# A change to a kernel

A Trainium2 kernel in raw Bass. Each change is traced through the code before it is run; then its result is given, and at the end why.

## The inputs

From the reference program:

~~~python
kernel_name = 'mk_adj_preln_d1_adj_r2_53883b'
_drawn_inputs = setup_inputs
def setup_inputs(seed: int=0):
    np.random.seed(seed)
    _w = jnp.asarray
    def _rec_inputs():
        import jax
        import jax.numpy as jnp
        _gk = jax.random.key(seed)
        x = 8.953e-05 + 1 * jax.random.normal(jax.random.fold_in(_gk, 1), (5000, 64), jnp.float32)
        _w = (1.0 + jnp.arange(5000, dtype=jnp.float32)) ** (-0.5)
        _w = _w / _w.mean()
        _pij = jnp.clip(0.0032 * _w[:, None] * _w[None, :], 0.0, 1.0)
        _a = jax.random.uniform(jax.random.fold_in(_gk, 2), (5000, 5000)) < _pij
        _a = jnp.logical_or(_a, jnp.eye(5000, dtype=bool))
        _af = _a.astype(jnp.float32)
        _af = _af * jax.random.uniform(jax.random.fold_in(_gk, 3), (5000, 5000), jnp.float32, 0.05, 1)
        adj = _af
        return (x, adj)
    x, adj = _rec_inputs()
    def _L0_gnn_setup():
        import jax, jax.numpy as jnp
        import numpy as np
        N = 5000
        F = 64
        H = 64
        EPS = 1e-07
        key = jax.random.key(seed)
        k1, k2, k3, k4, k5 = jax.random.split(key, 5)
        x = jax.random.normal(k1, (N, F), dtype=jnp.float32)
        adj_matrix = jax.random.uniform(k2, (N, N), dtype=jnp.float32)
        num_neighbors = jax.random.uniform(k3, (N,), dtype=jnp.float32)
        fc_w = jax.random.normal(k4, (H, 2 * F), dtype=jnp.float32) / np.sqrt(2 * F)
        fc_b = jax.random.normal(k5, (H,), dtype=jnp.float32) * 0.01
        return {'x': x, 'adj_matrix': adj_matrix, 'num_neighbors': num_neighbors, 'fc_w': fc_w, 'fc_b': fc_b}
    _L0_gnn_all = _L0_gnn_setup()
    _L0_gnn_in = {k: v for k, v in _L0_gnn_all.items() if k in ('num_neighbors', 'fc_w', 'fc_b')}
    del _L0_gnn_all
    return {'x': x, 'adj': adj, 'L0_gnn_num_neighbors': _L0_gnn_in['num_neighbors'], 'L0_gnn_fc_w': _L0_gnn_in['fc_w'], 'L0_gnn_fc_b': _L0_gnn_in['fc_b']}
def setup_inputs(seed=0):
    import zlib
    import numpy as np
    out = dict(_drawn_inputs(seed))
    spreads = {}
    factors = {}
    for name, (base, spread) in spreads.items():
        noise = np.random.default_rng([zlib.crc32(name.encode()), seed]).standard_normal(out[name].shape)
        drawn = base * np.exp(spread * noise) if base else spread * noise
        out[name] = jnp.asarray(drawn.astype(out[name].dtype))
    for name, factor in factors.items():
        out[name] = (out[name] * factor).astype(out[name].dtype)
    return out
~~~

## The kernel

This version passes the check below.

~~~python
from contextlib import ExitStack
import numpy as np
import concourse.bass as bass
from concourse import mybir
ALU = mybir.AluOpType
ACT = mybir.ActivationFunctionType
F32 = mybir.dt.float32
F32R = mybir.dt.float32r
AX_X = mybir.AxisListType.X
P = 128
BANK = 512
BANK_TILES = BANK // P
RAW = 6
SPLITS = RAW - 1
HALVES = 3
PEEL = (9, 15, 9)
ROUND = 8
LN_EPS = 1e-5
DIV_EPS = 1e-7
def gnn_layer(nc, x, adj_t, num_neighbors, fc_t, fc_b, out):
    N, F = x.shape
    CH = N // P
    REM = N - CH * P
    TILES = CH + 1
    assert 0 < REM <= 32 and TILES % ROUND == 0 and all((CH - k) % RAW == 0 for k in PEEL) and 2 * F == P
    GROUPS = [(0, 16, 0), (16, 16, 4), (32, 8, 2)]
    G = len(GROUPS)
    assert sum(g[1] for g in GROUPS) == TILES
    WIDE = GROUPS[0][1] * P
    ROUNDS = TILES // ROUND
    SUMS_AT = HALVES - 1
    TRANSPOSE_AT = {1 + 2 * r: r for r in range(ROUNDS)}
    HT_AT = {c + HALVES: r for c, r in TRANSPOSE_AT.items()}
    SELF_AT = {c + 2: r for c, r in TRANSPOSE_AT.items()}
    SELF_OUT_AT = {c + HALVES: r for c, r in SELF_AT.items()}
    NEIGHBOR_AT = [{}, {5: 0, 9: 1}, {2: 2, 3: 3}]
    FINISH_AT = [{c + HALVES: r for c, r in k.items()} for k in NEIGHBOR_AT]
    def cols(g):
        t0, tiles, _ = GROUPS[g]
        return t0 * P, min(N, (t0 + tiles) * P) - t0 * P
    def banks(g):
        w = cols(g)[1]
        return [(GROUPS[g][2] + b, b * BANK, min(BANK, w - b * BANK)) for b in range(-(-w // BANK))]
    def split_index(q, s):
        return q * SPLITS + s
    def half_slot(s):
        return s % HALVES
    def half_slot_free(n, s):
        last = [s - d for d in range(1, RAW + 1) if (s - d) % RAW != SPLITS and half_slot((s - d) % RAW) == half_slot(s)][0]
        return n + (last - s) + 1
    with ExitStack() as ctx:
        def sb(name, shape, dt=F32):
            return ctx.enter_context(nc.sbuf_tensor(name, shape, dt))
        def sem(name):
            return ctx.enter_context(nc.semaphore(name))
        raw = [sb(f"raw{s}", [P, WIDE]) for s in range(RAW)]
        hi = [sb(f"hi{s}", [P, WIDE], F32R) for s in range(HALVES)]
        lo = [sb(f"lo{s}", [P, WIDE], F32R) for s in range(HALVES)]
        adj_rem = sb("adj_rem", [REM, WIDE])
        x_sb = sb("x_sb", [P, TILES, F])
        h_sb = sb("h_sb", [P, TILES, F])
        square = sb("square", [P, TILES, F])
        self_sb = sb("self_sb", [P, TILES, F])
        h_parts = sb("h_parts", [P, TILES, 2, F], F32R)
        w_split = [sb(f"w_split{s}", [P, 2 * F], F32R) for s in range(SPLITS)]
        w_plain = sb("w_plain", [P, 2 * F])
        w_rem = sb("w_rem", [REM, 2 * F])
        ht = [sb(f"ht{i}", [F + 1, ROUND * P]) for i in range(2)]
        sums = sb("sums", [P, WIDE])
        prod = sb("prod", [P, ROUND * F])
        w_self = sb("w_self", [F + 1, F])
        w_nbr = sb("w_nbr", [2 * F, F])
        nn = sb("nn", [P, TILES])
        rnn = sb("rnn", [P, TILES])
        ident = sb("ident", [P, P])
        mean = sb("mean", [P, TILES])
        var = sb("var", [P, TILES])
        std = sb("std", [P, TILES])
        rstd = sb("rstd", [P, TILES])
        psum = [ctx.enter_context(nc.psum_tensor(f"bank{b}", [P, BANK], F32)) for b in range(8)]
        T_BANKS, S_BANK, Y_BANK = (2, 3), 0, [1, 1, 0, 1, 0]
        x_cleared = sem("x_cleared")
        x_loaded = [sem("x_loaded_first"), sem("x_loaded_rest")]
        nn_cleared = sem("nn_cleared")
        nn_loaded = sem("nn_loaded")
        weights_loaded = sem("weights_loaded")
        raw_loaded = [sem(f"raw_loaded{s}") for s in range(RAW)]
        rem_loaded = sem("rem_loaded")
        ln_dve = sem("ln_dve")
        ln_act = sem("ln_act")
        ident_cleared = sem("ident_cleared")
        ident_ready = sem("ident_ready")
        ones_ready = sem("ones_ready")
        h_hi_done = sem("h_hi_done")
        h_lo_done = sem("h_lo_done")
        plain_cleared = sem("plain_cleared")
        rem_ready = sem("rem_ready")
        staged = sem("staged")
        hi_done = sem("hi_done")
        lo_done = sem("lo_done")
        pe_done = sem("pe_done")
        rem_done = sem("rem_done")
        ht_transposed = sem("ht_transposed")
        ht_copied = sem("ht_copied")
        self_summed = sem("self_summed")
        self_copied = sem("self_copied")
        sums_copied = sem("sums_copied")
        y_ready = sem("y_ready")
        combine = sem("combine")
        out_ready = sem("out_ready")
        stored = sem("stored")
        rnn_chain = sem("rnn_chain")
        table_loaded = sem("table_loaded")
        LN_OPS = 8
        PARTS = [(0, ROUND), (ROUND, TILES)]
        x_main = x[0:CH * P, :].rearrange("(p t) f -> p t f", t=CH)
        nn_main = num_neighbors[0:CH * P].rearrange("(p t) -> p t", t=CH)
        nn_rem = num_neighbors[CH * P:N].rearrange("(p t) -> p t", t=1)
        out_main = out[0:CH * P, :].rearrange("(p t) f -> p t f", t=CH)
        bias_row = fc_b.rearrange("(a f) -> a f", a=1)
        def bcast(v):
            return v.unsqueeze(2).to_broadcast([P, v.shape[1], F])
        def steps(eng, g, step, between=None):
            for c in range(PEEL[g]):
                n = g * CH + c
                step(c, n, n // RAW, n % RAW)
                if between is not None:
                    between(c)
            with eng.Fori(0, (CH - PEEL[g]) // RAW) as it:
                for j in range(RAW):
                    c0 = PEEL[g] + j
                    n0 = g * CH + c0
                    step(it * RAW + c0, it * RAW + n0, it + n0 // RAW, n0 % RAW)
        def started(n, back):
            return not isinstance(n, int) or n >= back
        block = ctx.enter_context(nc.Block())
        @block.sync
        def _(sp):
            def load(g):
                c0, w = cols(g)
                def step(c, n, q, s):
                    if started(n, RAW):
                        if s < SPLITS:
                            sp.wait_ge(lo_done, split_index(q - 1, s) + 1)
                        else:
                            sp.wait_ge(pe_done, n - RAW + 1)
                    k0 = c * P
                    sp.dma_start(raw[s][:, 0:w], adj_t[bass.ds(k0, P), c0:c0 + w]).then_inc(raw_loaded[s], 16)
                return step
            def load_rem(g):
                c0, w = cols(g)
                if g:
                    sp.wait_ge(rem_done, g)
                sp.dma_start(adj_rem[:, 0:w], adj_t[CH * P:N, c0:c0 + w]).then_inc(rem_loaded, 16)
            def store(t0, t1):
                n_rows = min(t1, CH) - t0
                sp.dma_start(out_main[:, t0:t0 + n_rows, :], self_sb[:, t0:t0 + n_rows, :]).then_inc(stored, 16)
            sp.dma_start(x_sb[:, 0:ROUND, :], x_main[:, 0:ROUND, :]).then_inc(x_loaded[0], 16)
            sp.dma_start(x_sb[:, ROUND:CH, :], x_main[:, ROUND:CH, :]).then_inc(x_loaded[1], 16)
            sp.wait_ge(x_cleared, 1)
            sp.dma_start(x_sb[0:REM, CH, :], x[CH * P:N, :]).then_inc(x_loaded[1], 16)
            for g in range(G):
                steps(sp, g, load(g), lambda c, g=g: load_rem(g) if c == PEEL[g] - 1 else None)
                if g:
                    t0, tiles, _ = GROUPS[g - 1]
                    sp.wait_ge(out_ready, (t0 + tiles) // ROUND)
                    store(t0, t0 + tiles)
            t0, tiles, _ = GROUPS[G - 1]
            sp.wait_ge(out_ready, TILES // ROUND)
            store(t0, t0 + tiles)
            sp.dma_start(out[CH * P:N, :], self_sb[0:REM, CH, :]).then_inc(stored, 16)
            sp.wait_ge(stored, 16 * (G + 1))
        @block.gpsimd
        def _(pool):
            nc.gpsimd.memset(ident[:], 0.0).then_inc(ident_cleared, 1)
            pool.wait_ge(ident_cleared, 1)
            nc.gpsimd.affine_select(out=ident[:], in_=ident[:], compare_op=ALU.not_equal, fill=1.0, base=0,
                                    pattern=[[-1, P]], channel_multiplier=1).then_inc(ident_ready, 1)
            pool.wait_ge(plain_cleared, 2)
            pool.wait_ge(h_hi_done, 1)
            pool.wait_ge(h_lo_done, 1)
            def step(c, n, q, s):
                if started(n, RAW):
                    pool.wait_ge(pe_done, n - RAW + 1)
                if s < SPLITS:
                    nc.gpsimd.tensor_copy(w_split[s][:].rearrange("p (a b f) -> p a b f", a=1, b=2),
                                          h_parts[:, bass.ds(c, 1), :, :]).then_inc(staged, 1)
                else:
                    nc.gpsimd.tensor_copy(w_plain[:, 0:F].rearrange("p (a f) -> p a f", a=1),
                                          h_sb[:, bass.ds(c, 1), :]).then_inc(staged, 1)
            def rest_of_h(c):
                if c == ROUND - 1:
                    pool.wait_ge(h_hi_done, 2)
                    pool.wait_ge(h_lo_done, 2)
                    nc.gpsimd.tensor_copy(w_rem[:, 0:F], h_sb[0:REM, CH, :]).then_inc(rem_ready, 1)
            for g in range(G):
                steps(pool, g, step, rest_of_h if g == 0 else None)
        @block.scalar
        def _(act):
            act.wait_ge(nn_cleared, 1)
            nc.scalar.activation(std[:, 0:1], nn[:, 0:1], ACT.Sqrt).then_inc(table_loaded, 1)
            act.wait_ge(table_loaded, 1)
            act.dma_start(nn[:, 0:CH], nn_main).then_inc(nn_loaded, 16)
            act.dma_start(nn[0:REM, CH:TILES], nn_rem).then_inc(nn_loaded, 16)
            act.dma_start(w_self[0:F, :], fc_t[0:F, :]).then_inc(weights_loaded, 16)
            act.dma_start(w_self[F:F + 1, :], bias_row).then_inc(weights_loaded, 16)
            act.dma_start(w_nbr[0:F, :], fc_t[F:2 * F, :]).then_inc(weights_loaded, 16)
            act.dma_start(w_nbr[F:2 * F, :], fc_t[F:2 * F, :]).then_inc(weights_loaded, 16)
            def high(g):
                w = cols(g)[1]
                def step(c, n, q, s):
                    if s == SPLITS:
                        return
                    act.wait_ge(raw_loaded[s], 16 * q + 16)
                    free = half_slot_free(n, s)
                    if not isinstance(free, int) or free > 0:
                        act.wait_ge(pe_done, free)
                    nc.scalar.activation(hi[half_slot(s)][:, 0:w], raw[s][:, 0:w], ACT.Copy).then_inc(hi_done, 1)
                return step
            def ln_square(part):
                t0, t1 = PARTS[part]
                act.wait_ge(ln_dve, LN_OPS * part + 3)
                nc.scalar.activation(square[:, t0:t1, :], h_sb[:, t0:t1, :], ACT.Square).then_inc(ln_act, 1)
            def ln_std(part):
                t0, t1 = PARTS[part]
                act.wait_ge(ln_dve, LN_OPS * part + 5)
                nc.scalar.activation(std[:, t0:t1], var[:, t0:t1], ACT.Sqrt).then_inc(ln_act, 1)
            def split_h(part):
                t0, t1 = PARTS[part]
                act.wait_ge(ln_dve, LN_OPS * (part + 1))
                nc.scalar.activation(h_parts[:, t0:t1, 0, :], h_sb[:, t0:t1, :], ACT.Copy).then_inc(h_hi_done, 1)
            def copy_ht(r):
                for i, b in enumerate(T_BANKS):
                    act.wait_ge(ht_transposed, 2 * r + i + 1)
                    if r >= 2 and i == 0:
                        act.wait_ge(self_summed, r - 1)
                    nc.scalar.activation(ht[r % 2][0:F, i * BANK:(i + 1) * BANK], psum[b][0:F, :],
                                         ACT.Copy).then_inc(ht_copied, 1)
            def copy_sums(g):
                act.wait_ge(rem_done, g + 1)
                if g:
                    act.wait_ge(y_ready, (GROUPS[g - 1][0] + GROUPS[g - 1][1]) // ROUND)
                for b, c0, w in banks(g):
                    nc.scalar.activation(sums[:, c0:c0 + w], psum[b][:, 0:w], ACT.Copy).then_inc(sums_copied, 1)
            ln_square(0)
            ln_std(0)
            split_h(0)
            for g in range(G):
                def between(c, g=g):
                    if g == 0 and 1 <= c <= 3:
                        (ln_square, ln_std, split_h)[c - 1](1)
                    if g and c == SUMS_AT:
                        copy_sums(g - 1)
                    if g == 1 and c in HT_AT:
                        copy_ht(HT_AT[c])
                steps(act, g, high(g), between)
            copy_sums(G - 1)
        @block.vector
        def _(dve):
            nc.vector.memset(x_sb[:, CH, :], 0.0).then_inc(x_cleared, 1)
            nc.vector.memset(nn[:], 1.0).then_inc(nn_cleared, 1)
            for i in range(2):
                nc.vector.memset(ht[i][F:F + 1, :], 1.0).then_inc(ones_ready, 1)
            nc.vector.memset(w_plain[:], 0.0).then_inc(plain_cleared, 1)
            nc.vector.memset(w_rem[:], 0.0).then_inc(plain_cleared, 1)
            def low(g):
                w = cols(g)[1]
                def step(c, n, q, s):
                    if s == SPLITS:
                        return
                    dve.wait_ge(hi_done, split_index(q, s) + 1)
                    i = half_slot(s)
                    nc.vector.tensor_tensor(lo[i][:, 0:w], raw[s][:, 0:w], hi[i][:, 0:w].bitcast(F32),
                                            ALU.subtract).then_inc(lo_done, 1)
                return step
            def invert_neighbors():
                dve.wait_ge(nn_loaded, 32)
                nc.vector.tensor_scalar(nn[:], nn[:], DIV_EPS, None, ALU.add).then_inc(rnn_chain, 1)
                dve.wait_ge(rnn_chain, 1)
                nc.vector.reciprocal(rnn[:], nn[:]).then_inc(rnn_chain, 1)
            def center(part):
                t0, t1 = PARTS[part]
                if part:
                    dve.wait_ge(x_loaded[1], 32)
                else:
                    dve.wait_ge(x_loaded[0], 16)
                nc.vector.tensor_reduce(mean[:, t0:t1], x_sb[:, t0:t1, :], AX_X, ALU.add).then_inc(ln_dve, 1)
                dve.wait_ge(ln_dve, LN_OPS * part + 1)
                nc.vector.tensor_scalar(mean[:, t0:t1], mean[:, t0:t1], 1.0 / F, None, ALU.mult).then_inc(ln_dve, 1)
                dve.wait_ge(ln_dve, LN_OPS * part + 2)
                nc.vector.tensor_tensor(h_sb[:, t0:t1, :], x_sb[:, t0:t1, :], bcast(mean[:, t0:t1]),
                                        ALU.subtract).then_inc(ln_dve, 1)
            def variance(part):
                t0, t1 = PARTS[part]
                dve.wait_ge(ln_act, 2 * part + 1)
                nc.vector.tensor_reduce(var[:, t0:t1], square[:, t0:t1, :], AX_X, ALU.add).then_inc(ln_dve, 1)
                dve.wait_ge(ln_dve, LN_OPS * part + 4)
                nc.vector.tensor_scalar(var[:, t0:t1], var[:, t0:t1], 1.0 / F, LN_EPS, ALU.mult,
                                        ALU.add).then_inc(ln_dve, 1)
            def normalize(part):
                t0, t1 = PARTS[part]
                dve.wait_ge(ln_act, 2 * part + 2)
                nc.vector.reciprocal(rstd[:, t0:t1], std[:, t0:t1]).then_inc(ln_dve, 1)
                dve.wait_ge(ln_dve, LN_OPS * part + 6)
                nc.vector.tensor_tensor(h_sb[:, t0:t1, :], h_sb[:, t0:t1, :], bcast(rstd[:, t0:t1]),
                                        ALU.mult).then_inc(ln_dve, 1)
                dve.wait_ge(ln_dve, LN_OPS * part + 7)
                nc.vector.tensor_scalar(h_sb[:, t0:t1, :], h_sb[:, t0:t1, :], 0.0, None, ALU.max).then_inc(ln_dve, 1)
            def low_h(part):
                t0, t1 = PARTS[part]
                dve.wait_ge(h_hi_done, part + 1)
                nc.vector.tensor_tensor(h_parts[:, t0:t1, 1, :], h_sb[:, t0:t1, :],
                                        h_parts[:, t0:t1, 0, :].bitcast(F32), ALU.subtract).then_inc(h_lo_done, 1)
            def copy_self(r):
                dve.wait_ge(self_summed, r + 1)
                nc.vector.tensor_copy(self_sb[:, r * ROUND:(r + 1) * ROUND, :],
                                      psum[S_BANK][:].rearrange("p (t f) -> p t f", f=F)).then_inc(self_copied, 1)
            def finish(r):
                t = slice(r * ROUND, (r + 1) * ROUND)
                p3 = prod[:].rearrange("p (t f) -> p t f", f=F)
                dve.wait_ge(y_ready, r + 1)
                if r == 0:
                    dve.wait_ge(rnn_chain, 2)
                nc.vector.tensor_tensor(p3, psum[Y_BANK[r]][:].rearrange("p (t f) -> p t f", f=F),
                                        bcast(rnn[:, t]), ALU.mult).then_inc(combine, 1)
                dve.wait_ge(combine, 2 * r + 1)
                dve.wait_ge(self_copied, r + 1)
                nc.vector.tensor_tensor(self_sb[:, t, :], p3, self_sb[:, t, :], ALU.add).then_inc(combine, 1)
                dve.wait_ge(combine, 2 * r + 2)
                nc.vector.scalar_tensor_tensor(self_sb[:, t, :], self_sb[:, t, :], 0.0, x_sb[:, t, :],
                                               ALU.max, ALU.add).then_inc(out_ready, 1)
            center(0)
            variance(0)
            normalize(0)
            low_h(0)
            for g in range(G):
                def between(c, g=g):
                    if g == 0 and c <= 3:
                        (center, variance, normalize, low_h)[c](1)
                    if g == 0 and c == PEEL[g] - 1:
                        invert_neighbors()
                    if g == 1 and c in SELF_OUT_AT:
                        copy_self(SELF_OUT_AT[c])
                    if c in FINISH_AT[g]:
                        finish(FINISH_AT[g][c])
                steps(dve, g, low(g), between)
            finish(GROUPS[G - 1][0] // ROUND)
        @block.tensor
        def _(pe):
            def transpose_h(r):
                if r:
                    pe.wait_ge(ht_copied, 2 * r)
                else:
                    pe.wait_ge(sums_copied, len(banks(0)))
                for i in range(ROUND):
                    t = r * ROUND + i
                    b = T_BANKS[i // BANK_TILES]
                    last = nc.tensor.transpose(psum[b][0:F, (i % BANK_TILES) * P:(i % BANK_TILES + 1) * P],
                                               h_sb[:, t, :], ident[:])
                    if i % BANK_TILES == BANK_TILES - 1:
                        last.then_inc(ht_transposed, 1)
            def self_part(r):
                pe.wait_ge(ht_copied, 2 * (r + 1))
                if r:
                    pe.wait_ge(self_copied, r)
                for i in range(ROUND):
                    last = nc.tensor.matmul(psum[S_BANK][:, i * F:(i + 1) * F],
                                            ht[r % 2][:, i * P:(i + 1) * P], w_self[:], start=True, stop=True)
                last.then_inc(self_summed, 1)
            def neighbor_part(r, g):
                i0 = r * ROUND - GROUPS[g][0]
                before = sum(len(banks(k)) for k in range(g))
                pe.wait_ge(sums_copied, before + min(len(banks(g)), -(-(i0 + ROUND) // BANK_TILES)))
                users = [k for k in range(r) if Y_BANK[k] == Y_BANK[r]]
                if users:
                    pe.wait_ge(combine, 2 * users[-1] + 1)
                for i in range(ROUND):
                    last = nc.tensor.matmul(psum[Y_BANK[r]][:, i * F:(i + 1) * F],
                                            sums[:, (i0 + i) * P:(i0 + i + 1) * P], w_nbr[:], start=True, stop=True)
                last.then_inc(y_ready, 1)
            def remainder(g):
                pe.wait_ge(rem_loaded, 16 * (g + 1))
                for b, c0, w in banks(g):
                    last = nc.tensor.matmul(psum[b][:, 0:w], w_rem[:], adj_rem[:, c0:c0 + w], start=False, stop=True)
                last.then_inc(rem_done, 1)
            def multiply(g):
                def step(c, n, q, s):
                    first = isinstance(c, int) and c == 0
                    pe.wait_ge(staged, n + 1)
                    if s < SPLITS:
                        i = half_slot(s)
                        pe.wait_ge(hi_done, split_index(q, s) + 1)
                        for b, c0, w in banks(g):
                            nc.tensor.matmul(psum[b][:, 0:w], w_split[s][:], hi[i][:, c0:c0 + w],
                                             start=first, stop=False)
                        pe.wait_ge(lo_done, split_index(q, s) + 1)
                        for b, c0, w in banks(g):
                            last = nc.tensor.matmul(psum[b][:, 0:w], w_split[s][:], lo[i][:, c0:c0 + w],
                                                    start=False, stop=False)
                    else:
                        pe.wait_ge(raw_loaded[s], 16 * q + 16)
                        for b, c0, w in banks(g):
                            last = nc.tensor.matmul(psum[b][:, 0:w], w_plain[:], raw[s][:, c0:c0 + w],
                                                    start=first, stop=False)
                    last.then_inc(pe_done, 1)
                return step
            for g in range(G):
                if g == 2:
                    pe.wait_ge(ht_copied, 2 * (TILES // ROUND))
                def between(c, g=g):
                    if g == 1 and c in SELF_AT:
                        self_part(SELF_AT[c])
                    if g == 1 and c in TRANSPOSE_AT:
                        transpose_h(TRANSPOSE_AT[c])
                    if c in NEIGHBOR_AT[g]:
                        neighbor_part(NEIGHBOR_AT[g][c], g - 1)
                steps(pe, g, multiply(g), between)
                if g == 0:
                    pe.wait_ge(rem_ready, 1)
                    pe.wait_ge(ident_ready, 1)
                    pe.wait_ge(ones_ready, 2)
                    pe.wait_ge(weights_loaded, 64)
                remainder(g)
            neighbor_part(GROUPS[G - 1][0] // ROUND, G - 1)
def kernel(x, adj, L0_gnn_num_neighbors, L0_gnn_fc_w, L0_gnn_fc_b):
    import concourse.bacc as _bacc
    from concourse.bass_utils import run_bass_kernel_spmd as _run
    x = np.ascontiguousarray(x)
    n, f = x.shape
    whole = n // P * P
    order = np.concatenate([np.arange(whole).reshape(P, whole // P).T.ravel(), np.arange(whole, n)])
    arrays = {
        "x": x,
        "adj_t": np.ascontiguousarray(np.asarray(adj)[order][:, order].T),
        "num_neighbors": np.ascontiguousarray(L0_gnn_num_neighbors),
        "fc_t": np.ascontiguousarray(np.asarray(L0_gnn_fc_w).T),
        "fc_b": np.ascontiguousarray(L0_gnn_fc_b),
    }
    nc = _bacc.Bacc("TRN2", target_bir_lowering=False, num_devices=1)
    args = [nc.dram_tensor(k, v.shape, mybir.dt.from_np(v.dtype), kind="ExternalInput").ap() for k, v in arrays.items()]
    out = nc.dram_tensor("out", (n, f), F32, kind="ExternalOutput").ap()
    gnn_layer(nc, *args, out)
    r = _run(nc, [arrays], core_ids=[0])
    return r.results[0]["out"]
~~~

## The check

Each version is built for the chip and then run in the instruction-level simulator with its race detector on. The run must end, and the outputs must be finite and agree with the reference within bounds. A version can fail by a data race, a semaphore race, a deadlock, NaN or inf, wrong values, a read of memory that it has not written, or a refusal by the build. The simulator fills memory that was never written with NaN and refuses most reads of bytes that still belong to an earlier tile.

## Change 1, to the kernel above

~~~diff
--- before.py
+++ after.py
@@ -11,9 +11,12 @@
 BANK = 512
 BANK_TILES = BANK // P
 RAW = 6
+PLAIN = 2
 SPLITS = RAW - 1
+EXTRA = PLAIN
 HALVES = 3
-PEEL = (9, 15, 9)
+PEEL = (8, 14, 8)
+LAST = 1
 ROUND = 8
 LN_EPS = 1e-5
 DIV_EPS = 1e-7
@@ -22,18 +25,19 @@
     CH = N // P
     REM = N - CH * P
     TILES = CH + 1
-    assert 0 < REM <= 32 and TILES % ROUND == 0 and all((CH - k) % RAW == 0 for k in PEEL) and 2 * F == P
+    assert 0 < REM <= 32 and TILES % ROUND == 0 and all((CH - k - LAST) % RAW == 0 for k in PEEL) and 2 * F == P
     GROUPS = [(0, 16, 0), (16, 16, 4), (32, 8, 2)]
     G = len(GROUPS)
     assert sum(g[1] for g in GROUPS) == TILES
     WIDE = GROUPS[0][1] * P
     ROUNDS = TILES // ROUND
+    REM_AT = 7
     SUMS_AT = HALVES - 1
     TRANSPOSE_AT = {1 + 2 * r: r for r in range(ROUNDS)}
     HT_AT = {c + HALVES: r for c, r in TRANSPOSE_AT.items()}
     SELF_AT = {c + 2: r for c, r in TRANSPOSE_AT.items()}
-    SELF_OUT_AT = {c + HALVES: r for c, r in SELF_AT.items()}
-    NEIGHBOR_AT = [{}, {5: 0, 9: 1}, {2: 2, 3: 3}]
+    SELF_OUT_AT = {c + 2: r for c, r in SELF_AT.items()}
+    NEIGHBOR_AT = [{}, {5: 0, 9: 1}, {2: 2, 4: 3}]
     FINISH_AT = [{c + HALVES: r for c, r in k.items()} for k in NEIGHBOR_AT]
     def cols(g):
         t0, tiles, _ = GROUPS[g]
@@ -41,12 +45,14 @@
     def banks(g):
         w = cols(g)[1]
         return [(GROUPS[g][2] + b, b * BANK, min(BANK, w - b * BANK)) for b in range(-(-w // BANK))]
+    def plain(n, s):
+        return s == PLAIN or (isinstance(n, int) and n < EXTRA)
     def split_index(q, s):
-        return q * SPLITS + s
+        return q * SPLITS + s - (s > PLAIN) - EXTRA
     def half_slot(s):
-        return s % HALVES
+        return (s - (s > PLAIN)) % HALVES
     def half_slot_free(n, s):
-        last = [s - d for d in range(1, RAW + 1) if (s - d) % RAW != SPLITS and half_slot((s - d) % RAW) == half_slot(s)][0]
+        last = [s - d for d in range(1, RAW + 1) if (s - d) % RAW != PLAIN and half_slot((s - d) % RAW) == half_slot(s)][0]
         return n + (last - s) + 1
     with ExitStack() as ctx:
         def sb(name, shape, dt=F32):
@@ -62,8 +68,8 @@
         square = sb("square", [P, TILES, F])
         self_sb = sb("self_sb", [P, TILES, F])
         h_parts = sb("h_parts", [P, TILES, 2, F], F32R)
-        w_split = [sb(f"w_split{s}", [P, 2 * F], F32R) for s in range(SPLITS)]
-        w_plain = sb("w_plain", [P, 2 * F])
+        w_split = [sb(f"w_split{s}", [P, 2 * F], F32R) for s in range(RAW)]
+        w_plain = [sb(f"w_plain{s}", [P, 2 * F]) for s in range(PLAIN + 1)]
         w_rem = sb("w_rem", [REM, 2 * F])
         ht = [sb(f"ht{i}", [F + 1, ROUND * P]) for i in range(2)]
         sums = sb("sums", [P, WIDE])
@@ -121,16 +127,20 @@
         def bcast(v):
             return v.unsqueeze(2).to_broadcast([P, v.shape[1], F])
         def steps(eng, g, step, between=None):
-            for c in range(PEEL[g]):
+            def written_out(c):
                 n = g * CH + c
                 step(c, n, n // RAW, n % RAW)
+            for c in range(PEEL[g]):
+                written_out(c)
                 if between is not None:
                     between(c)
-            with eng.Fori(0, (CH - PEEL[g]) // RAW) as it:
+            with eng.Fori(0, (CH - PEEL[g] - LAST) // RAW) as it:
                 for j in range(RAW):
                     c0 = PEEL[g] + j
                     n0 = g * CH + c0
                     step(it * RAW + c0, it * RAW + n0, it + n0 // RAW, n0 % RAW)
+            for c in range(CH - LAST, CH):
+                written_out(c)
         def started(n, back):
             return not isinstance(n, int) or n >= back
         block = ctx.enter_context(nc.Block())
@@ -140,7 +150,7 @@
                 c0, w = cols(g)
                 def step(c, n, q, s):
                     if started(n, RAW):
-                        if s < SPLITS:
+                        if not plain(n - RAW, s):
                             sp.wait_ge(lo_done, split_index(q - 1, s) + 1)
                         else:
                             sp.wait_ge(pe_done, n - RAW + 1)
@@ -159,8 +169,23 @@
             sp.dma_start(x_sb[:, ROUND:CH, :], x_main[:, ROUND:CH, :]).then_inc(x_loaded[1], 16)
             sp.wait_ge(x_cleared, 1)
             sp.dma_start(x_sb[0:REM, CH, :], x[CH * P:N, :]).then_inc(x_loaded[1], 16)
+            def between(g):
+                def other(c):
+                    if c == REM_AT - 2:
+                        load_rem(g)
+                    if g == 0 and c == RAW - 1:
+                        load_small()
+                return other
+            def load_small():
+                sp.wait_ge(table_loaded, 1)
+                sp.dma_start(nn[:, 0:CH], nn_main).then_inc(nn_loaded, 16)
+                sp.dma_start(nn[0:REM, CH:TILES], nn_rem).then_inc(nn_loaded, 16)
+                sp.dma_start(w_self[0:F, :], fc_t[0:F, :]).then_inc(weights_loaded, 16)
+                sp.dma_start(w_self[F:F + 1, :], bias_row).then_inc(weights_loaded, 16)
+                sp.dma_start(w_nbr[0:F, :], fc_t[F:2 * F, :]).then_inc(weights_loaded, 16)
+                sp.dma_start(w_nbr[F:2 * F, :], fc_t[F:2 * F, :]).then_inc(weights_loaded, 16)
             for g in range(G):
-                steps(sp, g, load(g), lambda c, g=g: load_rem(g) if c == PEEL[g] - 1 else None)
+                steps(sp, g, load(g), between(g))
                 if g:
                     t0, tiles, _ = GROUPS[g - 1]
                     sp.wait_ge(out_ready, (t0 + tiles) // ROUND)
@@ -176,17 +201,17 @@
             pool.wait_ge(ident_cleared, 1)
             nc.gpsimd.affine_select(out=ident[:], in_=ident[:], compare_op=ALU.not_equal, fill=1.0, base=0,
                                     pattern=[[-1, P]], channel_multiplier=1).then_inc(ident_ready, 1)
-            pool.wait_ge(plain_cleared, 2)
+            pool.wait_ge(plain_cleared, PLAIN + 2)
             pool.wait_ge(h_hi_done, 1)
             pool.wait_ge(h_lo_done, 1)
             def step(c, n, q, s):
                 if started(n, RAW):
                     pool.wait_ge(pe_done, n - RAW + 1)
-                if s < SPLITS:
+                if not plain(n, s):
                     nc.gpsimd.tensor_copy(w_split[s][:].rearrange("p (a b f) -> p a b f", a=1, b=2),
                                           h_parts[:, bass.ds(c, 1), :, :]).then_inc(staged, 1)
                 else:
-                    nc.gpsimd.tensor_copy(w_plain[:, 0:F].rearrange("p (a f) -> p a f", a=1),
+                    nc.gpsimd.tensor_copy(w_plain[s][:, 0:F].rearrange("p (a f) -> p a f", a=1),
                                           h_sb[:, bass.ds(c, 1), :]).then_inc(staged, 1)
             def rest_of_h(c):
                 if c == ROUND - 1:
@@ -199,17 +224,10 @@
         def _(act):
             act.wait_ge(nn_cleared, 1)
             nc.scalar.activation(std[:, 0:1], nn[:, 0:1], ACT.Sqrt).then_inc(table_loaded, 1)
-            act.wait_ge(table_loaded, 1)
-            act.dma_start(nn[:, 0:CH], nn_main).then_inc(nn_loaded, 16)
-            act.dma_start(nn[0:REM, CH:TILES], nn_rem).then_inc(nn_loaded, 16)
-            act.dma_start(w_self[0:F, :], fc_t[0:F, :]).then_inc(weights_loaded, 16)
-            act.dma_start(w_self[F:F + 1, :], bias_row).then_inc(weights_loaded, 16)
-            act.dma_start(w_nbr[0:F, :], fc_t[F:2 * F, :]).then_inc(weights_loaded, 16)
-            act.dma_start(w_nbr[F:2 * F, :], fc_t[F:2 * F, :]).then_inc(weights_loaded, 16)
             def high(g):
                 w = cols(g)[1]
                 def step(c, n, q, s):
-                    if s == SPLITS:
+                    if plain(n, s):
                         return
                     act.wait_ge(raw_loaded[s], 16 * q + 16)
                     free = half_slot_free(n, s)
@@ -237,7 +255,7 @@
                     nc.scalar.activation(ht[r % 2][0:F, i * BANK:(i + 1) * BANK], psum[b][0:F, :],
                                          ACT.Copy).then_inc(ht_copied, 1)
             def copy_sums(g):
-                act.wait_ge(rem_done, g + 1)
+                act.wait_ge(pe_done, CH * (g + 1))
                 if g:
                     act.wait_ge(y_ready, (GROUPS[g - 1][0] + GROUPS[g - 1][1]) // ROUND)
                 for b, c0, w in banks(g):
@@ -245,10 +263,11 @@
             ln_square(0)
             ln_std(0)
             split_h(0)
+            ln_square(1)
             for g in range(G):
                 def between(c, g=g):
-                    if g == 0 and 1 <= c <= 3:
-                        (ln_square, ln_std, split_h)[c - 1](1)
+                    if g == 0 and c in (3, 4):
+                        (ln_std, split_h)[c - 3](1)
                     if g and c == SUMS_AT:
                         copy_sums(g - 1)
                     if g == 1 and c in HT_AT:
@@ -261,12 +280,12 @@
             nc.vector.memset(nn[:], 1.0).then_inc(nn_cleared, 1)
             for i in range(2):
                 nc.vector.memset(ht[i][F:F + 1, :], 1.0).then_inc(ones_ready, 1)
-            nc.vector.memset(w_plain[:], 0.0).then_inc(plain_cleared, 1)
-            nc.vector.memset(w_rem[:], 0.0).then_inc(plain_cleared, 1)
+            for w in (*w_plain, w_rem):
+                nc.vector.memset(w[:], 0.0).then_inc(plain_cleared, 1)
             def low(g):
                 w = cols(g)[1]
                 def step(c, n, q, s):
-                    if s == SPLITS:
+                    if plain(n, s):
                         return
                     dve.wait_ge(hi_done, split_index(q, s) + 1)
                     i = half_slot(s)
@@ -333,10 +352,12 @@
             variance(0)
             normalize(0)
             low_h(0)
+            center(1)
+            variance(1)
             for g in range(G):
                 def between(c, g=g):
-                    if g == 0 and c <= 3:
-                        (center, variance, normalize, low_h)[c](1)
+                    if g == 0 and c in (3, 4):
+                        (normalize, low_h)[c - 3](1)
                     if g == 0 and c == PEEL[g] - 1:
                         invert_neighbors()
                     if g == 1 and c in SELF_OUT_AT:
@@ -379,15 +400,17 @@
                                             sums[:, (i0 + i) * P:(i0 + i + 1) * P], w_nbr[:], start=True, stop=True)
                 last.then_inc(y_ready, 1)
             def remainder(g):
+                pe.wait_ge(rem_ready, 1)
                 pe.wait_ge(rem_loaded, 16 * (g + 1))
                 for b, c0, w in banks(g):
-                    last = nc.tensor.matmul(psum[b][:, 0:w], w_rem[:], adj_rem[:, c0:c0 + w], start=False, stop=True)
+                    last = nc.tensor.matmul(psum[b][:, 0:w], w_rem[:], adj_rem[:, c0:c0 + w], start=False, stop=False)
                 last.then_inc(rem_done, 1)
             def multiply(g):
                 def step(c, n, q, s):
                     first = isinstance(c, int) and c == 0
+                    end = isinstance(c, int) and c == CH - 1
                     pe.wait_ge(staged, n + 1)
-                    if s < SPLITS:
+                    if not plain(n, s):
                         i = half_slot(s)
                         pe.wait_ge(hi_done, split_index(q, s) + 1)
                         for b, c0, w in banks(g):
@@ -396,18 +419,20 @@
                         pe.wait_ge(lo_done, split_index(q, s) + 1)
                         for b, c0, w in banks(g):
                             last = nc.tensor.matmul(psum[b][:, 0:w], w_split[s][:], lo[i][:, c0:c0 + w],
-                                                    start=False, stop=False)
+                                                    start=False, stop=end)
                     else:
                         pe.wait_ge(raw_loaded[s], 16 * q + 16)
                         for b, c0, w in banks(g):
-                            last = nc.tensor.matmul(psum[b][:, 0:w], w_plain[:], raw[s][:, c0:c0 + w],
-                                                    start=first, stop=False)
+                            last = nc.tensor.matmul(psum[b][:, 0:w], w_plain[s][:], raw[s][:, c0:c0 + w],
+                                                    start=first, stop=end)
                     last.then_inc(pe_done, 1)
                 return step
             for g in range(G):
                 if g == 2:
                     pe.wait_ge(ht_copied, 2 * (TILES // ROUND))
                 def between(c, g=g):
+                    if c == REM_AT:
+                        remainder(g)
                     if g == 1 and c in SELF_AT:
                         self_part(SELF_AT[c])
                     if g == 1 and c in TRANSPOSE_AT:
@@ -416,11 +441,9 @@
                         neighbor_part(NEIGHBOR_AT[g][c], g - 1)
                 steps(pe, g, multiply(g), between)
                 if g == 0:
-                    pe.wait_ge(rem_ready, 1)
                     pe.wait_ge(ident_ready, 1)
                     pe.wait_ge(ones_ready, 2)
                     pe.wait_ge(weights_loaded, 64)
-                remainder(g)
             neighbor_part(GROUPS[G - 1][0] // ROUND, G - 1)
 def kernel(x, adj, L0_gnn_num_neighbors, L0_gnn_fc_w, L0_gnn_fc_b):
     import concourse.bacc as _bacc
~~~

### Trace

1. Hunks in order.
- Constants: `PLAIN = 2`, `EXTRA = 2`, `PEEL = (8, 14, 8)`, `LAST = 1`, a new assert, `REM_AT = 7`, `SELF_OUT_AT` at +2, neighbor 3 moved to c=4.
- `plain`, `split_index`, `half_slot` and `half_slot_free` are rewritten.
- `w_split` has 6 tensors and `w_plain` 3.
- `steps` writes out c=38 after the loop.
- SP: the raw-slot wait uses `plain`; `load_rem` moves to c=5; `load_small` takes over the nn and weight DMAs.
- Pool: waits for 4 clears and writes `w_plain[s]`.
- ACT: loses its `table_loaded` wait and its DMAs; `copy_sums` waits on `pe_done`; `ln_square(1)` moves ahead of the groups.
- DVE: four memsets; `center(1)` and `variance(1)` move ahead.
- PE: `remainder` runs after c=7, and the stop flag moves to c=38.

2. Shapes. N=5000 gives CH=39, REM=8, TILES=40. 39-8-1=30 and 39-14-1=24 are multiples of 6. The loops cover c=8..37, 14..37 and 8..37, so c=38 is traced once. SBUF grows by three 512-byte tensors, which is small. The largest new hook is `SELF_OUT_AT` 5,7,9,11,13, below 14. `FINISH_AT` is {8,12} and {5,7}, below 14 and 8. `REM_AT` is 7, below 8. No hook is lost.

3. Do the split indices count the real increments? n=0,1,2 are plain. n=3: 0+3-1-2=0; n=4: 1; n=5: 2; n=6 (q=1,s=0): 5-2=3; n=7: 4; n=8 plain; n=9: 5+3-1-2=5. Contiguous. In the loop n is not an int, so only s==2 is plain, right for n≥8. Group 1 begins at n=39 (s=3), group 2 at n=78 (s=0), and the final steps n=38, 77, 116 have s=2, 5, 2. All engines use the same `plain(n, s)`.

4. Is a half slot overwritten early? Slots for s=0,1,3,4,5 are 0,1,2,0,1.
- s=0: the previous user is s=4, two steps back, giving `pe_done` ≥ n-1.
- s=1: s=5, also n-1.
- s=3: itself, n-5.
- s=4: s=0 with d=4, n-3; n=4 waits for 1.
- s=5: s=1, n-3.
- PE waits `hi_done` and `lo_done` before its reads, and its `pe_done` follows them, so this covers hi, lo and DVE's reads.

5. Raw reuse. n=6 and n=7 take `not plain(n - RAW, s)` false and wait `pe_done` 1 and 2, right because DVE never touched those blocks. n=8 waits `pe_done` 3. n=9 waits `lo_done` ≥ split_index(0,3)+1 = 1, which n=3 supplies. n=38 waits `pe_done` 33. Each `raw_loaded[s]` has one load in flight, since its reader waited for the former one.

6. Staging. Does `w_plain[0]` or `[1]` have an unwritten second half? `for w in (*w_plain, w_rem)` makes 3+1=4 increments and Pool waits `PLAIN + 2` = 4. Pool fills columns 0:64 before `staged`, and PE waits `staged` n+1. `w_split[0]` is first written at n=6, before its first read; `w_split[2]` is never used. The start matmul at n=0 uses 128 stationary columns, so all partitions of banks 0..3 are started.

7. Layer norm order, as a deadlock question. DVE: center(0), variance(0), normalize(0) reach `ln_dve` 8; low_h(0) waits `h_hi_done` 1; center(1) reaches 11; variance(1) waits `ln_act` 3. ACT: square(0), std(0), split_h(0), then square(1) waiting for 11, which raises `ln_act` to 3. DVE then reaches 13. At c=3 ACT does hi(3), then ln_std(1) waiting for 13; DVE does lo(3), then normalize(1) waiting for `ln_act` 4, reaching 16. At c=4 ACT's hi(4) needs `pe_done` 1, supplied by plain step 0, then split_h(1) runs; DVE does lo(4) and low_h(1). No cycle.

8. Removed ACT wait: `std[:, 0:1]` is written by the table activation and again by ln_std(0). Is that write pair unordered? ln_square(0) lies between them, and ln_std(0) waits `ln_dve` 5, which DVE reaches only after `ln_act` 1 from ln_square(0). The Trainium skill's PSUM page states that ScalarE's queue is strict FIFO; ln_square(0) has completed behind the table activation by then. The stale case the skill measures on VectorE is a directly following dependent read, and one intervening op removes it. Closed, though it is the least firmly synchronized pair.

9. `load_small`. SP waits `table_loaded`; ACT's activation waited `nn_cleared` and read nn, so both memset and read precede the DMA. It follows six loads that need no slot wait. `invert_neighbors` waits `nn_loaded` 32 and PE waits `weights_loaded` 64, matching two and four DMAs.

10. Remainder. Pool writes `w_rem` at c=7 after `h_hi_done` and `h_lo_done` 2; PE's `remainder(0)` after step 7 waits `rem_ready`. Pool needs only `pe_done` 2 there. `load_rem(1)` waits `rem_done` 1, long met; `rem_loaded` goes 16, 32, 48. The matmuls have start=False in banks already started at c=0, so they accumulate. `copy_sums` waits 39, 78, 117; PE completes matmuls in program order, so the remainder is inside the awaited value.

11. Group 1 hooks. PE stops after c=1 in transpose(0) for `sums_copied` 4; ACT's high(c=0..2) need `pe_done` 34, 37, 38, then copy_sums(0) needs 39. Supplied. PE stops after c=3+2r in self_part(r) for `ht_copied`; ACT at c=4+2r needs at most the step two before, which is done. DVE copy_self(r) at c=5+2r needs `self_summed` r+1; the hi ahead of it needs at most step c-2=3+2r, whose `pe_done` precedes self_part. At c=9 neighbor 1 waits `combine` 1 from finish(0) at c=8, and `y_ready` 1 came at c=5. No circle.

12. Group 2 and banks. Can neighbor(2) write bank 0 while copy_self(4) reads it? copy_self(4) runs at group 1 c=13; PE at n=78 and 79 waits `lo_done` from later DVE instructions in a strict FIFO. Closed. neighbor(2) waits `sums_copied` 6, neighbor(3) at c=4 waits 8 and `combine` 3, and finish(3) at c=7 follows. copy_sums(2) waits `y_ready` 4. neighbor(4) waits 10 and `combine` 5. Banks 2,3 are free by `ht_copied` 10. Columns 904:1024 of `sums` hold finite group 1 data and feed only unstored rows.

13. Forecast. No count, slot or clear disagrees. The riskiest new access is the second write of `std[:, 0:1]` without ACT's own wait, closed by `act.wait_ge(ln_dve, LN_OPS * part + 5)` behind ln_square(0). The version should pass.

Verdict before the run: it passes the check (chance of passing: 88 in 100).

### Result

The version passed the check.

## Why change 1 passed

A near version deadlocked:

~~~text
DeadlockException: Deadlock detected!
simulate(): machine quiescent with 5 timeline(s) still parked — deadlock:
  Core 0: DVE waits for an instruction of its own.
  The program has branches, so an instruction said to be still to come may never run.
  Core 0: DVE is stuck at I-1233 (EventSemaphore, just before kernel.py:347): combine (Sem133) is 7 and must be >= 9. DVE I-1234 (TensorTensor, kernel.py:347) would add 1, but comes 1 instruction after this wait, on the same engine.
[cut]
~~~

From that version to this one:

~~~diff
--- before.py
+++ after.py
@@ -38,5 +38,5 @@
     SELF_AT = {c + 2: r for c, r in TRANSPOSE_AT.items()}
     SELF_OUT_AT = {c + 2: r for c, r in SELF_AT.items()}
-    NEIGHBOR_AT = [{}, {5: 0, 9: 1}, {2: 2, 5: 3}]
+    NEIGHBOR_AT = [{}, {5: 0, 9: 1}, {2: 2, 4: 3}]
     FINISH_AT = [{c + HALVES: r for c, r in k.items()} for k in NEIGHBOR_AT]
     def cols(g):
~~~

The easiest place to break is the hook table against the shortened `PEEL`. `steps` calls `between(c)` only inside `for c in range(PEEL[g])`; neither the loop nor the final `written_out` calls it. Group 2 now has `PEEL` 8, so only c=0..7 are visited.

`FINISH_AT` adds `HALVES` = 3 to each key of `NEIGHBOR_AT`. With `{2: 2, 4: 3}` the finishes fall at c=5 and c=7, the last visited step. `finish(4)` is called after the groups, so all five run in order.

The near version had `{2: 2, 5: 3}`, which puts `finish(3)` at c=8, never visited. `finish(0)`, `finish(1)` and `finish(2)` leave `combine` at 6. `finish(4)` still gets past `y_ready`, because `neighbor_part(4, 2)` needs only `combine` 5. Its product raises `combine` to 7, then `dve.wait_ge(combine, 2 * r + 1)` asks for 9. The message prints exactly that: 7, needed 9, and the next increment one instruction later on DVE itself.

The deciding rule comes from the code: a hook at or past `PEEL[g]` is silently dropped. The message confirms it.

The trace in hindsight. The forecast was right. Step 2 decided it: it sets `FINISH_AT` {5,7} against 8 and ends "No hook is lost", which is the very point the near version broke; step 12 repeats that finish(3) follows at c=7. Step 13 ranked the second write of `std[:, 0:1]` as riskiest instead, while the near run points to the hook table. The pass settles, for the simulator, the doubt of step 8 about the removed ACT wait; there the trace leaned on a VectorE measurement for a ScalarE pair, and the chip is not run.

To carry over. When a change shortens a written-out prologue that carries hooks, check every hook index, including those derived by adding an offset, against the new length, and then count the semaphore totals that the hooks supply.
